# A change to a kernel

A Trainium2 kernel in raw Bass. Each change is traced through the code before it is run; then its result is given, and at the end why.

## The inputs

The reference program's inputs, by name, type and shape:

~~~text
x: float32 [8, 64, 512]
ctx_1024: float32 [8, 1601, 512]
mask_BxS2_bk0: bool [8, 1601]
L0_xattn_kv_gate: float32 []
L0_xattn_gamma_media: float32 [512]
L0_xattn_beta_media: float32 [512]
L0_xattn_gamma_lat: float32 [512]
L0_xattn_beta_lat: float32 [512]
L0_xattn_Wq: float32 [512, 512]
L0_xattn_Wk: float32 [512, 512]
L0_xattn_Wv: float32 [512, 512]
L0_xattn_Wout: float32 [512, 512]
L0_ffn_shared_w1: float32 [2048, 512]
L0_ffn_shared_w2: float32 [512, 2048]
L0_ffn_experts_w1: float32 [8, 2048, 512]
L0_ffn_experts_w2: float32 [8, 512, 2048]
L0_ffn_gate_w: float32 [8, 512]
~~~

## The kernel

This version passes the check below. Parts that the changes do not touch are left out, as marked.

~~~python
from contextlib import ExitStack
import concourse.bass as bass
from concourse import mybir
F32 = mybir.dt.float32
F16 = mybir.dt.float16
U8 = mybir.dt.uint8
U32 = mybir.dt.uint32
I32 = mybir.dt.int32
ALU = mybir.AluOpType
ACT = mybir.ActivationFunctionType
AX = mybir.AxisListType
P = 128
EPS = 1e-5
WEIGHT_SCALE = 256.0
UNSCALE = 1.0 / WEIGHT_SCALE
MASKED = -1e30
LOWEST = -3.0e38
def perceiver_kernel(nc, x, ctx_in, mask, kv_gate, gamma_media, beta_media, gamma_media_cols, gamma_lat, beta_lat,
                     wq, wk_t, wv, wout, w1, w2, gate_w_t, kv_latents, out):
    B, NQ, D = x.shape
    F = ctx_in.shape[1]
    HEADS = 8
    DH = D // HEADS
    DT = D // P
    TOK = B * NQ
    TT = TOK // P
    HQ_TILES = HEADS * NQ // P
    SCALE = float(DH) ** -0.5
    FULL = F // P
    REM = F - FULL * P
    MT = FULL + 1
    KT = MT + 1
    LAT = MT
    KEYS = F + NQ
    CHUNKS = 4
    CH = 416
    LAST = KEYS - (CHUNKS - 1) * CH
    LAST_MEDIA = LAST - NQ
    assert LAST <= 512 and FULL == 12 and DT == 4 and HQ_TILES == 4 and TT == 4
    es = ExitStack()
    first_half = ExitStack()
    with es:
        def keep(name, shape, dt):
            return es.enter_context(nc.sbuf_tensor(name, shape, dt))
        def sb(name, shape, dt):
            return first_half.enter_context(nc.sbuf_tensor(name, shape, dt))
        def sem(name):
            return es.enter_context(nc.semaphore(name))
        xres = keep("residual", [P, TT, D], F32)
        oT = [keep("heads_t_hi", [P, HQ_TILES, TOK], F16), keep("heads_t_lo", [P, HQ_TILES, TOK], F16)]
        ident = keep("ident", [P, P], F32)
        E = gate_w_t.shape[2]
        wo = [keep("wout_hi", [P, DT, D], F16), keep("wout_lo", [P, DT, D], F16)]
        gw = [keep("gate_w_hi", [P, DT, E], F16), keep("gate_w_lo", [P, DT, E], F16)]
        wo_f = sb("wout_f32", [P, DT, D], F32)
        gw_f = sb("gate_w_f32", [P, DT, E], F32)
# ... lines 57 to 65 stand in the diff
        qnow = [sb("q_now_hi", [P, HQ_TILES, P], F16), sb("q_now_lo", [P, HQ_TILES, P], F16)]
        mask_u8 = sb("mask_u8", [P, F], U8)
        mask_f = sb("mask_bias", [P, F], F32)
        gm_bc = sb("gamma_media_bc", [P, D], F32)
        bm_bc = sb("beta_media_bc", [P, D], F32)
        gm_col = sb("gamma_media_col", [P, DT], F32)
        gate_c = sb("kv_gate_col", [P, 1], F32)
        usb = sb("u_rows", [P, 2, D], F32)
        uT = [sb("u_cols_hi", [P, DT, P], F16), sb("u_cols_lo", [P, DT, P], F16)]
        stats = sb("stats", [P, MT, 6], F32)
        mv = sb("mean_var", [P, MT, 2], F32)
        rstd = sb("rstd", [P, MT], F32)
        half = sb("minus_half", [P, MT], F32)
        masked = sb("masked_bias", [P, 1], F32)
        bk = sb("beta_wk", [P, DT], F32)
        bkh = [sb("beta_wk_hi", [P, DT], F16), sb("beta_wk_lo", [P, DT], F16)]
        qb_all = sb("q_beta_all", [P, B * HQ_TILES], F32)
        qb_now = sb("q_beta_now", [P, HQ_TILES], F32)
# ... lines 84 to 86 left out
        unorm = sb("u_norm", [P, 4], F32)
        spare = sb("spare", [P, 1 + HQ_TILES * CHUNKS], F32)
        pool_spare = sb("pool_spare", [P, 1], F32)
        psim = [first_half.enter_context(nc.psum_tensor(f"p_sim{i}", [P, 512], F32)) for i in range(CHUNKS)]
        ptp = [first_half.enter_context(nc.psum_tensor(f"p_tp{i}", [P, 512], F32)) for i in range(2)]
        pum = first_half.enter_context(nc.psum_tensor("p_u_media", [P, 512], F32))
# ... lines 93 to 100 stand in the diff
        s_id, s_half, s_zero = sem("ident_ready"), sem("minus_half_ready"), sem("q_blockdiag_zeroed")
# ... lines 102 to 108 stand in the diff
        s_bk, s_qb, s_qbs = sem("beta_wk_ready"), sem("q_beta_product"), sem("q_beta_ready")
        s_wo, s_woh, s_wol = sem("wout_gate_w_loaded"), sem("wout_hi_ready"), sem("wout_lo_ready")
        s_ctx, s_mk = sem("ctx_loaded"), sem("mask_loaded")
        s_mc, s_mf = sem("mask_as_float"), sem("mask_ready")
        s_bs, s_ve, s_rd = sem("media_stats"), sem("media_var"), sem("media_rstd")
        s_norm = sem("media_normalised")
        s_nh, s_nl = sem("media_rows_hi_ready"), sem("media_rows_lo_ready")
# ... lines 116 to 134 left out
        def cells(t, last, tiles=range(KT)):
            return kept([r for k in tiles for r in AFTER[t].get(k, [])], last)
        def media_bank(t):
            return psim[3] if t == HQ_TILES - 1 else pum
        def rows(k):
            return P if k < FULL else (REM if k == FULL else NQ)
# ... lines 141 to 172 stand in the diff
            pool.dma_start(bl_bc, beta_lat.broadcast_to((P, D))).then_inc(s_aff, 16)
            pool.dma_start(gm_bc[:], gamma_media.broadcast_to((P, D))).then_inc(s_aff, 16)
# ... lines 175 to 180 stand in the diff
            pool.wait_ge(s_id, 1)
            pool.affine_select(out=ident[:], in_=ident[:], compare_op=ALU.not_equal, fill=1.0, base=0,
                               pattern=[[-1, P]], channel_multiplier=1).then_inc(s_id, 1)
            pool.wait_ge(s_half, 2)
# ... lines 185 to 190 stand in the diff
            def mask_bias(b1):
                pool.wait_ge(s_mk, b1 * 16)
                pool.tensor_tensor(pool_spare[:], masked[:], masked[:], ALU.add)
                pool.tensor_copy(mask_f[:], mask_u8[:]).then_inc(s_mc, 1)
                pool.wait_ge(s_mc, b1)
                pool.tensor_tensor(mask_f[:], mask_f[:], masked[:, 0:1].broadcast_to((P, F)), ALU.mult).then_inc(s_mf, 1)
            media_rstd(1)
            mask_bias(1)
            with pool.Fori(1, B) as b:
                media_rstd(b + 1)
                pool.wait_ge(s_sfree, CHUNKS * HQ_TILES * b)
                mask_bias(b + 1)
        @block.scalar
        def _(act):
            def split_hi(out_, in_, scale=1.0):
                return act.activation(out_, in_, ACT.Copy, scale=scale)
            act.wait_ge(s_wq, 16)
            split_hi(wqs[0], wq_f, WEIGHT_SCALE).then_inc(s_whi, 1)
            act.wait_ge(s_wk, 16)
# ... lines 210 to 215 stand in the diff
            act.wait_ge(s_zero, 1)
            for t in range(HQ_TILES):
                act.wait_ge(s_qp, t + 1)
                for i in range(2):
                    src = [*ptp, pum, pul][t][64 * i:64 * i + 64, :].rearrange("p (b n) -> p b n", n=NQ)
                    last = split_hi(qbd[0][64 * i:64 * i + 64, :, t, 64 * i:64 * i + 64], src, UNSCALE)
                last.then_inc(s_qhi, 1)
            rnd = [0]
            def take(kind, b):
                if kind[0] in "xq":
                    r = PREP.index(kind)
                    p, done = psim[r % 3], s_xhi
                    act.wait_ge(s_xp, NPREP * b + r + 1)
                else:
                    r = rnd[0]
                    rnd[0] += 1
                    p, done = ptp[r % 2], s_thi
                    act.wait_ge(s_tp, ROUNDS * b + r + 1)
                if kind[0] == "P":
                    dst = pT[kind[1] % 2][0]
                    if kind[2] < 3:
                        split_hi(dst[:, 4 * kind[2]:4 * kind[2] + 4, :], p[:].rearrange("p (k q) -> p k q", q=P)).then_inc(done, 1)
                    else:
                        split_hi(dst[0:REM, FULL, :], p[0:REM, 0:P])
                        split_hi(dst[0:NQ, LAT, :], p[0:NQ, P:2 * P]).then_inc(done, 1)
                elif kind[0] == "x":
# ... lines 242 to 245 left out
                    elif i == 12:
                        for dt in range(DT):
                            last = act.activation(xT[0][:, dt, FULL * P:F], p[:, dt * REM:(dt + 1) * REM], ACT.Copy,
                                                  scale=gm_col[:, dt:dt + 1])
                        last.then_inc(done, 1)
                    else:
                        split_hi(xT[0][:, :, F:KEYS], p[:].rearrange("p (t q) -> p t q", t=DT)[:, :, 0:NQ]).then_inc(done, 1)
                elif kind[0] == "q":
                    split_hi(qp[0][:, kind[1], :], p[:], UNSCALE).then_inc(done, 1)
                elif kind[0] == "U":
                    split_hi(uT[0][:], p[:].rearrange("p (t q) -> p t q", t=DT)).then_inc(done, 1)
# ... lines 257 to 261 left out
            def exponentials(t, b):
                act.wait_ge(s_rm, 4 * (HQ_TILES * b + t) + 4)
# ... lines 264 to 270 left out
            def row_high(b, first):
                act.wait_ge(s_norm, MT * (b + 1))
                act.wait_ge(s_ctx, 48 * (b + 1))
                if not first:
                    act.wait_ge(s_pv, HQ_TILES * b)
                for k in range(KT):
                    n = NQ if k == LAT else P
                    split_hi(xn[0][0:n, k, :], xs[0:n, k, :]).then_inc(s_nh, 1)
            def batch(b, first, last):
                row_high(b, first)
                if not first:
# ... lines 282 to 284 left out
                if not first:
# ... lines 286 to 290 left out
                if last:
                    act.wait_ge(s_wo, 32)
                    split_hi(wo[0][:], wo_f[:], WEIGHT_SCALE).then_inc(s_woh, 1)
                    split_hi(gw[0][:], gw_f[:], WEIGHT_SCALE).then_inc(s_woh, 1)
# ... lines 295 to 305 left out
            with act.Fori(1, B - 1) as b:
                batch(b, False, False)
            batch(B - 1, False, True)
            take(("U", 3), B - 1)
            take(("V", 3), B - 1)
        @block.vector
# ... lines 312 to 319 stand in the diff
                for t in range(TT):
                    last = dve.bn_stats(stats[:, t, :], src[:, t, :])
                last.then_inc(s_st, 1)
                dve.wait_ge(s_st, 3 * rep + 1)
                if rep:
                    dve.wait_ge(s_rs, 1)
# ... lines 326 to 329 left out
                dve.tensor_scalar(mv[:, 0:TT, 1], mv[:, 0:TT, 1], EPS, None, ALU.add).then_inc(s_st, 1)
                dve.wait_ge(s_rs, rep + 1)
                for t in range(TT):
                    last = dve.tensor_scalar(lat[:, t, :], src[:, t, :], mv[:, t, 0:1], rstd[:, t:t + 1], ALU.subtract, ALU.mult)
                last.then_inc(s_lr, 1)
                dve.wait_ge(s_lr, rep + 1)
            dve.wait_ge(s_aff, 96)
            for t in range(TT):
                last = dve.tensor_tensor(lat[:, t, :], lat[:, t, :], gl_bc, ALU.mult)
            last.then_inc(s_lr, 1)
# ... lines 340 to 378 stand in the diff
                    return
                last.then_inc(s_bs, 1)
                dve.wait_ge(s_bs, 2 * b1 - 1)
                dve.tensor_copy(spare[:, 0:1], stats[:, MT - 1, 0:1])
                for k in range(MT):
                    last = dve.bn_aggr(mv[:, k, :], stats[:, k, :])
                last.then_inc(s_bs, 1)
                dve.wait_ge(s_bs, 2 * b1)
                dve.tensor_scalar(mv[:, :, 1], mv[:, :, 1], EPS, None, ALU.add).then_inc(s_ve, 1)
            def queries(b):
                for h in range(2):
                    last = dve.tensor_copy(qnow[h][:], qbd[h][:, bass.ds(b, 1), :, :].rearrange("p o t q -> p (o t) q"))
                last.then_inc(s_qn, 1)
            rnd = [0]
            def take(kind, b):
                if kind[0] in "xq":
                    r = PREP.index(kind)
                    p, done = psim[r % 3], s_xfree
                    dve.wait_ge(s_xhi, NPREP * b + r + 1)
                else:
                    r = rnd[0]
                    rnd[0] += 1
                    p, done = ptp[r % 2], s_tfree
                    dve.wait_ge(s_thi, ROUNDS * b + r + 1)
                if kind[0] == "P":
                    hi, lo = pT[kind[1] % 2]
                    if kind[2] < 3:
                        s = slice(4 * kind[2], 4 * kind[2] + 4)
                        split_lo(lo[:, s, :], p[:].rearrange("p (k q) -> p k q", q=P), hi[:, s, :]).then_inc(done, 1)
                    else:
                        split_lo(lo[0:REM, FULL, :], p[0:REM, 0:P], hi[0:REM, FULL, :])
                        split_lo(lo[0:NQ, LAT, :], p[0:NQ, P:2 * P], hi[0:NQ, LAT, :]).then_inc(done, 1)
                elif kind[0] == "x":
                    i = kind[1]
                    if i < 12:
                        s = slice((i // 4) * 512, (i // 4) * 512 + 512)
                        split_lo(xT[1][:, i % 4, s], p[:], xT[0][:, i % 4, s], gm_col[:, i % 4:i % 4 + 1]).then_inc(done, 1)
                    elif i == 12:
# ... lines 417 to 420 left out
                    else:
                        split_lo(xT[1][:, :, F:KEYS], p[:].rearrange("p (t q) -> p t q", t=DT)[:, :, 0:NQ],
                                 xT[0][:, :, F:KEYS]).then_inc(done, 1)
                elif kind[0] == "q":
                    split_lo(qp[1][:, kind[1], :], p[:], qp[0][:, kind[1], :], UNSCALE).then_inc(done, 1)
                elif kind[0] == "U":
                    split_lo(uT[1][:], p[:].rearrange("p (t q) -> p t q", t=DT), uT[0][:]).then_inc(done, 1)
# ... lines 428 to 433 left out
            def chunk_max(t, c, b):
                dve.wait_ge(s_sim, CHUNKS * (HQ_TILES * b + t) + c + 1)
                dve.tensor_copy(spare[:, 1 + CHUNKS * t + c:2 + CHUNKS * t + c], psim[c][:, 0:1])
                m = LAST_MEDIA if c == CHUNKS - 1 else CH
                lo = c * CH
                ins = dve.tensor_tensor_reduce(probs[t % 2][:, lo:lo + m], psim[c][:, 0:m], mask_f[:, lo:lo + m], SCALE, LOWEST,
                                               ALU.add, ALU.max, cmax[:, t % 2, c:c + 1])
                if c == CHUNKS - 1:
                    ins = dve.tensor_scalar(probs[t % 2][:, F:KEYS], psim[c][:, m:m + NQ], SCALE, LOWEST, ALU.mult, ALU.max,
                                            accum_out=cmax[:, t % 2, 4:5])
                ins.then_inc(s_sfree, 1)
            def row_max(t, b):
                n = 4 * (HQ_TILES * b + t)
                c, m = cmax[:, t % 2, :], rmax[:, t % 2, :]
                dve.wait_ge(s_sfree, CHUNKS * (HQ_TILES * b + t) + CHUNKS)
                dve.tensor_reduce(m[:, 0:1], c[:, 0:4], AX.X, ALU.max).then_inc(s_rm, 1)
                dve.wait_ge(s_rm, n + 1)
                dve.scalar_tensor_tensor(m[:, 1:2], m[:, 0:1], qb_now[:, t:t + 1], c[:, 4:5], ALU.add, ALU.max).then_inc(s_rm, 1)
                dve.wait_ge(s_rm, n + 2)
                dve.tensor_scalar(m[:, 2:3], m[:, 1:2], -1.0, None, ALU.mult).then_inc(s_rm, 1)
                dve.tensor_tensor(m[:, 3:4], qb_now[:, t:t + 1], m[:, 1:2], ALU.subtract).then_inc(s_rm, 1)
            def attended(t, b):
                n = 6 * (HQ_TILES * b + t)
                s = rsum[:, t % 2, :]
                dve.tensor_tensor(unorm[:, 0:1], s[:, 0:1], s[:, 1:2], ALU.add).then_inc(s_u, 1)
# ... lines 459 to 461 left out
                dve.tensor_tensor(unorm[:, 2:3], unorm[:, 1:2], s[:, 0:1], ALU.mult).then_inc(s_u, 1)
                dve.wait_ge(s_pv, HQ_TILES * b + t + 1)
                dve.scalar_tensor_tensor(usb[:, 0, :], media_bank(t)[:], unorm[:, 1:2], gm_bc[:], ALU.mult, ALU.mult).then_inc(s_u, 1)
                dve.wait_ge(s_u, n + 4)
                dve.scalar_tensor_tensor(usb[:, 1, :], bm_bc[:], unorm[:, 2:3], usb[:, 0, :], ALU.mult, ALU.add).then_inc(s_u, 1)
                dve.wait_ge(s_u, n + 5)
                dve.scalar_tensor_tensor(usb[:, 0, :], pul[:], unorm[:, 1:2], usb[:, 1, :], ALU.mult, ALU.add).then_inc(s_u, 1)
            def row_low(tiles, b):
                for k in tiles:
                    n = NQ if k == LAT else P
                    dve.wait_ge(s_nh, KT * b + k + 1)
                    dve.tensor_tensor(xn[1][0:n, k, :], xs[0:n, k, :], xn[0][0:n, k, :], ALU.subtract).then_inc(s_nl, 1)
            def normalise(tiles, n):
                dve.wait_ge(s_rd, n)
# ... lines 476 to 486 stand in the diff
                dve.tensor_copy(qb_now[:], qb_all[:, bass.ds(b * HQ_TILES, HQ_TILES)]).then_inc(s_qbn, 1)
                dve.wait_ge(s_mf, b + 1)
                for c in range(CHUNKS):
                    chunk_max(0, c, b)
                    if c < 3:
# ... lines 492 to 495 left out
                if not first:
                    rnd[0] = ROUNDS - 2
                    take(("U", 3), b - 1)
                row_low(range(11, KT), b)
                chunk_max(1, 0, b)
                chunk_max(1, 1, b)
                if not first:
# ... lines 503 to 513 left out
                else:
                    dve.wait_ge(s_woh, 2)
                    for dt in range(DT):
                        split_lo(wo[1][:, dt, :], wo_f[:, dt, :], wo[0][:, dt, :], WEIGHT_SCALE)
                    split_lo(gw[1][:], gw_f[:], gw[0][:], WEIGHT_SCALE).then_inc(s_wol, 1)
                attended(0, b)
                for c in range(CHUNKS):
# ... lines 521 to 531 left out
                for c in range(CHUNKS):
                    chunk_max(3, c, b)
                    if not last and c < 2:
                        normalise(range(2 * c, 2 * c + 2), b + 2)
# ... lines 536 to 540 left out
                for r in cells(2, last):
                    take(r, b + 1 if r[0] in "xq" else b)
                    if r in NORMALISED_AFTER and not last:
                        normalise(NORMALISED_AFTER[r], b + 2)
# ... lines 545 to 547 left out
            NORMALISED_AFTER = {("P", 2, 2): range(4, 6), ("x", 0): range(6, 8), ("x", 2): range(8, 10), ("P", 2, 3): range(10, 12),
                                ("V", 1): range(12, MT)}
            batch(0, True, False)
            with dve.Fori(1, B - 1) as b:
                batch(b, False, False)
            batch(B - 1, False, True)
            attended(3, B - 1)
            take(("U", 3), B - 1)
            take(("V", 3), B - 1)
        @block.tensor
        def _(pe):
            def product(out_, lhs, rhs, first, last):
                pe.matmul(out_, lhs[0], rhs[0], start=first, stop=False)
                pe.matmul(out_, lhs[0], rhs[1], start=False, stop=False)
                return pe.matmul(out_, lhs[1], rhs[0], start=False, stop=last)
            pe.wait_ge(s_id, 2)
            pe.wait_ge(s_lat, TT)
            for dt in range(DT):
                for t in range(TT):
                    last = pe.transpose(psim[dt][:, t * P:(t + 1) * P], lat[:, t, dt * P:(dt + 1) * P], ident[:])
                last.then_inc(s_ltp, 1)
            pe.wait_ge(s_wlo, 1)
            pe.wait_ge(s_llo, DT)
            for t in range(HQ_TILES):
                for dt in range(DT):
# ... lines 573 to 585 stand in the diff
                if kind[0] in "xq":
                    r = PREP.index(kind)
                    p, done = psim[r % 3], s_xp
                    if r >= 3:
                        pe.wait_ge(s_xfree, NPREP * b + r - 2)
                    elif not (isinstance(b, int) and b == 0):
                        pe.wait_ge(s_sfree, CHUNKS * (HQ_TILES * b - 1) + r + 1)
                else:
                    r = rnd[0]
                    rnd[0] += 1
                    p, done = ptp[r % 2], s_tp
                    if not (isinstance(b, int) and b == 0 and r < 2):
                        pe.wait_ge(s_tfree, ROUNDS * b + r - 1)
                if kind[0] == "P":
                    t, g = kind[1], kind[2]
                    if g == 0:
                        pe.wait_ge(s_exp, HQ_TILES * b + t + 1)
                    tiles = range(4 * g, 4 * g + 4) if g < 3 else (FULL, LAT)
                    for i, k in enumerate(tiles):
                        n = rows(k)
                        c = k * P if k < LAT else F
                        last = pe.transpose(p[0:n, i * P:(i + 1) * P], probs[t % 2][:, c:c + n], ident[:])
                elif kind[0] == "x":
                    i = kind[1]
                    if i < 12:
                        if i % 4 == 0:
                            pe.wait_ge(s_norm, MT * b + 4 * (i // 4) + 4)
                        for j in range(4):
                            last = pe.transpose(p[:, j * P:(j + 1) * P], xs[:, (i // 4) * 4 + j, (i % 4) * P:(i % 4 + 1) * P], ident[:])
                    else:
                        k, n = (FULL, REM) if i == 12 else (LAT, P)
                        pe.wait_ge(s_norm, MT * (b + 1)) if i == 12 else pe.wait_ge(s_ctx, 48 * (b + 1))
                        for dt in range(DT):
                            last = pe.transpose(p[:, dt * n:(dt + 1) * n], xs[0:n, k, dt * P:(dt + 1) * P], ident[0:n, 0:n])
                elif kind[0] == "q":
                    dt = kind[1]
                    pe.wait_ge(s_qn, b + 1)
                    for t in range(HQ_TILES):
                        last = product(p[:, t * P:(t + 1) * P], [w[:, t, dt * P:(dt + 1) * P] for w in wk], [q[:, t, :] for q in qnow], True, True)
                elif kind[0] == "U":
                    u_round[kind[1]] = r
                    pe.wait_ge(s_u, 6 * (HQ_TILES * b + kind[1]) + 6)
                    for dt in range(DT):
# ... lines 629 to 634 stand in the diff
                last.then_inc(done, 1)
                return r
# ... lines 637 to 643 stand in the diff
                    last = product(psim[c][:, 0:n], [q[:, dt, t * P:(t + 1) * P] for q in qp],
                                   [v[:, dt, c * CH:c * CH + n] for v in xT], dt == 0, dt == DT - 1)
                last.then_inc(s_sim, 1)
            def attend(t, k, b):
                if k == 0:
                    if t == HQ_TILES - 1:
                        pe.wait_ge(s_sfree, CHUNKS * (HQ_TILES * b + t) + CHUNKS)
                    elif not (isinstance(b, int) and b == 0 and t == 0):
                        pe.wait_ge(s_u, 6 * (HQ_TILES * b + t) - 2)
                    if t == 0:
                        pe.wait_ge(s_nl, KT * (b + 1))
                if k == LAT and not (isinstance(b, int) and b == 0 and t == 0):
                    pe.wait_ge(s_u, 6 * (HQ_TILES * b + t))
                if k % 4 == 0:
                    pe.wait_ge(s_tfree, ROUNDS * b + p_rounds[t][k // 4] + 1)
                n = rows(k)
                o = pul if k == LAT else media_bank(t)
                last = product(o[:], [q[0:n, k, :] for q in pT[t % 2]], [v[0:n, k, :] for v in xn],
# ... lines 662 to 671 stand in the diff
                        attend(t, k, b)
                        for r in cells(t, last, [k]):
                            n = give(r, b + 1 if r[0] in "xq" else b)
                            if r[0] == "P":
                                p_rounds[r[1]].append(n)
                pe.wait_ge(s_xfree, NPREP * (b + 1))
                for c in range(CHUNKS):
                    scores(0, c, b)
                if not first:
                    rnd[0] = ROUNDS - 2
                    give(("U", 3), b - 1)
                for c in range(CHUNKS):
                    scores(1, c, b)
                    if c == 1:
                        if not first:
# ... lines 687 to 693 left out
                for t in (1, 2):
                    for c in range(CHUNKS):
# ... lines 696 to 702 left out
            with pe.Fori(1, B - 1) as b:
                batch(b, False, False)
            batch(B - 1, False, True)
            give(("U", 3), B - 1)
            give(("V", 3), B - 1)
        first_half.close()
        second_half(nc, es, xres, oT, ident, wo, gw, s_wol, w1, w2, out)
def second_half(nc, es, xres, oT, ident, wo, gw, s_wol, w1, w2, out):
    TT, D = xres.shape[1], xres.shape[2]
    DT = D // P
    TOK = TT * P
    NQ = P // 2
    NSETS, NJ, _, _, HC = w1.shape
# ... lines 716 to 718 left out
    def sb(name, shape, dt):
        return es.enter_context(nc.sbuf_tensor(name, shape, dt))
    def sem(name):
        return es.enter_context(nc.semaphore(name))
# ... lines 723 to 759 left out
    before = sb("before", [P, P], F16)
# ... lines 761 to 792 left out
    s_half, s_zero, s_iota = sem("minus_half2_ready"), sem("self_probs_zeroed"), sem("iota_ready")
# ... lines 794 to 805 left out
    s_wlo = [sem(f"w{k + 1}_lo_ready") for k in range(2)]
# ... lines 807 to 837 left out
    def _(sp):
        def load(s, j, first):
            sets = slice(s, s + 1) if isinstance(s, int) else bass.ds(s, 1)
            for k, w in enumerate((w1, w2)):
                if not first:
                    sp.wait_ge(s_wh[k], NJ * s + j - 1)
                    sp.wait_ge(s_wlo[k], NJ * s + j - 1)
                sp.dma_start(wst[k][j % 2][:], w[sets, j].rearrange("o p t h -> p (o t) h")).then_inc(s_wl[k][j % 2], 16)
# ... lines 846 to 850 left out
        for i in range(TT):
            sp.wait_ge(s_ye, i + 1)
            sp.dma_start(out.rearrange("b n d -> (b n) d")[i * P:(i + 1) * P, :], x2[:, i, :]).then_inc(s_out, 16)
        sp.wait_ge(s_out, 16 * TT)
    @block.gpsimd
    def _(pool):
# ... lines 857 to 866 left out
        def block_(e, k, n, parity, prefetch):
# ... lines 868 to 871 left out
            pool.tensor_tensor(slot_now[:], slot[:, :, experts].rearrange("p t o -> p (t o)"),
                               block_start[:, ks].broadcast_to((P, TT)), ALU.subtract).then_inc(s_sn, 1)
# ... lines 874 to 882 left out
    def _(act):
# ... lines 884 to 895 left out
        act.wait_ge(s_zero, 1)
# ... lines 897 to 907 left out
        def hidden(j):
            for ht in range(HT):
# ... lines 910 to 913 left out
                act.activation(hf[:, ht % 2, :], pb[4 + ht % 2][:], ACT.Silu, scale=UNSCALE).then_inc(s_hf, 1)
# ... lines 915 to 936 left out
        def block_(e, k, n, parity, prefetch):
# ... lines 938 to 941 left out
            def silu(j):
# ... lines 943 to 945 left out
                act.activation(bf[:, j % 2, :], pb[4 + j % 2][:], ACT.Silu, scale=UNSCALE).then_inc(s_bf, 1)
# ... lines 947 to 966 left out
    def _(dve):
        def low(s, j, k, parity, chunk):
            hi, lo = split_weights(parity, chunk, k)
            dve.wait_ge(s_wh[k], NJ * s + j + 1)
            for t in range(4):
                last = dve.scalar_tensor_tensor(lo[:, t, :], wst[k][j % 2][:, t, :], WEIGHT_SCALE, hi[:, t, :], ALU.mult, ALU.subtract)
            last.then_inc(s_wlo[k], 1)
        dve.memset(pbd, 0.0).then_inc(s_zero, 1)
# ... lines 975 to 982 left out
        def layernorm(src, dst, ready, n, done, make):
            for i in range(TT):
                make(i)
                dve.wait_ge(ready, i + 1)
                last = dve.bn_stats(stats[:, i, :], src[:, i, :])
# ... lines 988 to 993 left out
            dve.tensor_scalar(mv[:, :, 1], mv[:, :, 1], EPS, None, ALU.add).then_inc(s_st, 1)
            dve.wait_ge(s_rs, n + 1)
            for i in range(TT):
                dve.tensor_scalar(dst[:, i, :], src[:, i, :], mv[:, i, 0:1], rstd[:, i:i + 1],
                                  ALU.subtract, ALU.mult).then_inc(done, 1)
        def add_projected(i):
            dve.wait_ge(s_y, i + 1)
            dve.scalar_tensor_tensor(x1[:, i, :], pb[i][:], UNSCALE, xres[:, i, :], ALU.mult, ALU.add).then_inc(s_x1, 1)
        def add_attended(i):
            dve.wait_ge(s_so, i + 1)
            dve.tensor_tensor(x2[:, i, :], pb[4 + i][:], x1[:, i, :], ALU.add).then_inc(s_x2, 1)
        layernorm(x1, x2n, s_x1, 0, s_n2, add_projected)
        low(0, 0, 0, 0, 0)
        for i in range(TT):
            dve.wait_ge(s_ss, i + 1)
            for b in range(2):
                r = slice(NQ * b, NQ * b + NQ)
                last = dve.tensor_reduce(smax[r, i:i + 1], pb[i][r, r], AX.X, ALU.max, negate=True)
            last.then_inc(s_mx, 1)
# ... lines 1013 to 1019 stand in the diff
        for i in range(TT):
            c = slice(i * P, (i + 1) * P)
            dve.wait_ge(s_h3, i + 1)
            dve.tensor_tensor(x3T[1][:, :, c], pb[i][:].rearrange("p (t q) -> p t q", q=P), x3T[0][:, :, c], ALU.subtract).then_inc(s_l3, 1)
        def hidden(j):
            for ht in range(HT):
                n = HT * j + ht
                dve.wait_ge(s_hf, n + 1)
                if j >= 2:
                    dve.wait_ge(s_yp, TT * (j - 1))
# ... lines 1030 to 1040 stand in the diff
            dve.max(top[:, i, :], logits[:, i, :]).then_inc(s_g2, 1)
        for i in range(TT):
            dve.wait_ge(s_g2, i + 1)
            dve.max_index(topi[:, i, :], top[:, i, :], logits[:, i, :]).then_inc(s_g3, 1)
            dve.tensor_tensor(gate[:, i, 0:1], top[:, i, 1:2], top[:, i, 0:1], ALU.subtract).then_inc(s_gt, 1)
        dve.wait_ge(s_g3, TT)
# ... lines 1047 to 1054 left out
        dve.tensor_tensor(chosen[:], hot[0][:], hot[1][:], ALU.add).then_inc(s_rt, 1)
# ... lines 1056 to 1058 left out
        for i in range(TT):
            dve.wait_ge(s_r3h, i + 1)
            dve.tensor_tensor(x3r[1][:, i, :], x3n[:, i, :], x3r[0][:, i, :], ALU.subtract).then_inc(s_r3l, 1)
        dve.wait_ge(s_ge, 1)
        dve.tensor_scalar(gate[:, :, 2], gate[:, :, 1], 1.0, None, ALU.add).then_inc(s_g4, 1)
# ... lines 1064 to 1066 left out
        dve.tensor_tensor(gate[:, :, 2], gate[:, :, 3], gate[:, :, 1], ALU.mult).then_inc(s_g4, 1)
        dve.wait_ge(s_g4, 4)
        for i in range(TT):
            last = dve.tensor_scalar(first_gate[:, i, :], hot[0][:, i, :], gate[:, i, 3:4], None, ALU.mult)
        last.then_inc(s_g5, 1)
        dve.wait_ge(s_g5, 1)
        for i in range(TT):
            last = dve.scalar_tensor_tensor(gates[:, i, :], hot[1][:, i, :], gate[:, i, 2:3], first_gate[:, i, :], ALU.mult, ALU.add)
# ... lines 1075 to 1078 left out
        dve.tensor_tensor(gsplit[:, :, :, 1], gates[:], gsplit[:, :, :, 0], ALU.subtract).then_inc(s_g5, 1)
        low(0, 2, 0, 0, 0)
        dve.wait_ge(s_rk, 1)
        dve.scalar_tensor_tensor(rank1[:], p_t[:, 0:TT * E].rearrange("p (t e) -> p t e", e=E), 1.0, chosen[:], ALU.add, ALU.mult).then_inc(s_rt, 1)
        dve.wait_ge(s_rt, 4)
        dve.tensor_scalar(slot[:], rank1[:], -1.0, None, ALU.add).then_inc(s_rt, 1)
        counts = p_t[0:1, TT * E:(TT + 1) * E]
        dve.tensor_copy(table[0:1, 0:E], counts)
        dve.tensor_scalar(run[:, 3, PAD:], counts, P + 0.5, 1.0, ALU.is_gt, ALU.add).then_inc(s_rt, 1)
        for i, k in enumerate((2, 3)):
            dve.wait_ge(s_rt, 6 + i)
            dst = run[:, 2 if k == 2 else 0, PAD:]
            dve.scalar_tensor_tensor(dst, counts, k * P + 0.5, run[:, 3 if k == 2 else 2, PAD:], ALU.is_gt, ALU.add).then_inc(s_rt, 1)
        for i in range(3):
            a, b = i % 2, (i + 1) % 2
            dve.wait_ge(s_rt, 8 + i)
            dve.tensor_tensor(run[:, b, PAD:], run[:, a, PAD:], run[:, a, PAD - (1 << i):PAD + E - (1 << i)], ALU.add).then_inc(s_rt, 1)
# ... lines 1096 to 1107 left out
        def y_low(n):
            dve.wait_ge(s_yh, n + 1)
            dve.scalar_tensor_tensor(yb[1][:], p_y[:], gslot[:, 0:1], yb[0][:], ALU.mult, ALU.subtract).then_inc(s_yl, 1)
        def block_(e, k, n, parity, prefetch):
# ... lines 1112 to 1115 left out
            def hidden_low(j):
                dve.wait_ge(s_bhh, n * NJ + (j + 1))
                dve.tensor_tensor(bT[1][:, j, :], bf[:, j % 2, :], bT[0][:, j, :], ALU.subtract).then_inc(s_bl, 1)
# ... lines 1119 to 1136 left out
        for i in range(TT):
            dve.wait_ge(s_yp, NJ * TT + i + 1)
            dve.scalar_tensor_tensor(x2[:, i, :], pb[i][:], UNSCALE, x2[:, i, :], ALU.mult, ALU.add).then_inc(s_ye, 1)
    @block.tensor
    def _(pe):
        def product(out_, lhs, rhs, first, last):
            pe.matmul(out_, lhs[0], rhs[0], start=first, stop=False)
            pe.matmul(out_, lhs[0], rhs[1], start=False, stop=False)
            return pe.matmul(out_, lhs[1], rhs[0], start=False, stop=last)
# ... lines 1146 to 1174 left out
        def hidden(j):
            pe.wait_ge(s_wlo[0], j + 1)
# ... lines 1177 to 1184 left out
        def output(j):
            pe.wait_ge(s_wlo[1], j + 1)
# ... lines 1187 to 1222 left out
        def block_(e, k, n, parity, prefetch):
            def b_hidden(j):
                if isinstance(k, int):
                    pe.wait_ge(s_wlo[0], (e + 1) * NJ + (j + 1))
# ... lines 1227 to 1234 left out
            def b_output(j):
                if isinstance(k, int):
                    pe.wait_ge(s_wlo[1], (e + 1) * NJ + (j + 1))
# ... lines 1238 to 1266 left out
def kernel(x, ctx_1024, mask_BxS2_bk0, L0_xattn_kv_gate, L0_xattn_gamma_media, L0_xattn_beta_media, L0_xattn_gamma_lat,
# ... lines 1268 to 1274 left out
    def given(name, a):
        arrays[name] = np.ascontiguousarray(a)
        return nc.dram_tensor(name, arrays[name].shape, mybir.dt.from_np(arrays[name].dtype), kind="ExternalInput").ap()
    D = x.shape[2]
    DT = D // P
    HC = 512
    w1 = np.concatenate([np.asarray(L0_ffn_shared_w1)[None], np.asarray(L0_ffn_experts_w1)])
    w2 = np.concatenate([np.asarray(L0_ffn_shared_w2)[None], np.asarray(L0_ffn_experts_w2)])
    sets, hidden, _ = w1.shape
# ... lines 1284 to 1288 left out
    perceiver_kernel(
        nc,
        x=given("x", np.asarray(x)),
        ctx_in=given("ctx", np.asarray(ctx_1024)),
        mask=given("mask", np.asarray(mask_BxS2_bk0)),
# ... lines 1294 to 1306 left out
        kv_latents=nc.dram_tensor("kv_latents", (x.shape[0] * x.shape[1], D), F32, kind="Internal").ap(),
# ... lines 1308 to 1311 left out
~~~

## The check

Each version is built for the chip and then run in the instruction-level simulator with its race detector on. The run must end, and the outputs must be finite and agree with the reference within bounds. A version can fail by a data race, a semaphore race, a deadlock, NaN or inf, wrong values, a read of memory that it has not written, or a refusal by the build. The simulator fills memory that was never written with NaN and refuses most reads of bytes that still belong to an earlier tile. The race detector takes semaphore waits and drains, with what follows from them, as order. Queue order serves between TensorE's matmuls and transposes, except in the row-tile case below; on another engine it does not order a compute instruction's write after an earlier compute instruction's read, whatever the distance. It also counts as data races, when nothing orders them, two engines on one PSUM bank and 32-partition quadrant, reads included; two matmuls from different row tiles of one tiling mode into one bank and quadrant; and two Pool instructions in which different Q7 cores both read or both write the same 16 partitions, the cores being counted from each operand's start partition. A wait on an engine's compute instruction covers its earlier compute instructions. Most reads of SBUF or PSUM bytes last written under another tensor's name are refused, padding included.

## Change 1, to the kernel above

~~~diff
--- before.py
+++ after.py
@@ -57,9 +57,13 @@
         xs = sb("media_f32", [P, KT, D], F32)
         xn = [sb("media_rows_hi", [P, KT, D], F16), sb("media_rows_lo", [P, KT, D], F16)]
         xT = [sb("media_cols_hi", [P, DT, KEYS + 1], F16), sb("media_cols_lo", [P, DT, KEYS + 1], F16)]
-        probs = [sb(f"probs{i}", [P, KEYS], F32) for i in range(2)]
-        pT = [[sb(f"probs_t{i}_{h}", [P, KT, P], F16) for h in ("hi", "lo")] for i in range(2)]
-        qp = [sb("q_keyspace_hi", [P, DT, 512], F16), sb("q_keyspace_lo", [P, DT, 512], F16)]
+        probs_all = sb("probs", [P, 2 * KEYS], F32)
+        probs = [probs_all[:, i * KEYS:(i + 1) * KEYS] for i in range(2)]
+        pT_all = sb("probs_t", [P, 4 * KT * P], F16)
+        pT = [[pT_all[:, (2 * i + h) * KT * P:(2 * i + h + 1) * KT * P].rearrange("p (k q) -> p k q", q=P) for h in range(2)]
+              for i in range(2)]
+        qp_all = sb("q_keyspace", [P, 2 * DT * 512], F16)
+        qp = [qp_all[:, h * DT * 512:(h + 1) * DT * 512].rearrange("p (t q) -> p t q", q=512) for h in range(2)]
         wk = [sb("wk_t_hi", [P, DT, D], F16), sb("wk_t_lo", [P, DT, D], F16)]
         wvs = [sb("wv_hi", [P, DT, D], F16), sb("wv_lo", [P, DT, D], F16)]
         qbd = [sb("q_blockdiag_hi", [P, B, HQ_TILES, P], F16), sb("q_blockdiag_lo", [P, B, HQ_TILES, P], F16)]
@@ -93,8 +97,11 @@
         pul = first_half.enter_context(nc.psum_tensor("p_u_latent", [P, 512], F32))
         lat = xT[0][:, :, :].rearrange("p a b -> p (a b)").bitcast(F32)[:, 0:TT * D].rearrange("p (t d) -> p t d", t=TT)
         kvl = xT[1][:, :, :].rearrange("p a b -> p (a b)").bitcast(F32)[:, 0:TT * D].rearrange("p (t d) -> p t d", t=TT)
-        wq_f, wk_f, wv_f = xs[:, 0:4, :], xs[:, 4:8, :], xs[:, 8:12, :]
-        gl_bc, bl_bc = xs[:, 12, :], xs[:, 13, :]
+        wq_f = pT_all[:].bitcast(F32)[:, 0:DT * D].rearrange("p (t d) -> p t d", t=DT)
+        wk_f = probs_all[:, 0:DT * D].rearrange("p (t d) -> p t d", t=DT)
+        wv_f = qp_all[:].bitcast(F32).rearrange("p (t d) -> p t d", t=DT)
+        gl_bc = pT_all[:].bitcast(F32)[:, DT * D:(DT + 1) * D]
+        bl_bc = probs_all[:, DT * D:(DT + 1) * D]
         latT = [xn[h][:, 0:4, :] for h in range(2)]
         wqs = [xn[h][:, 4:8, :] for h in range(2)]
         s_xin, s_aff, s_wq, s_wk, s_wv = sem("x_loaded"), sem("affine_loaded"), sem("wq_loaded"), sem("wk_loaded"), sem("wv_loaded")
@@ -102,7 +109,8 @@
         s_st = sem("setup_stats")
         s_rs, s_lr, s_bt, s_qbn = sem("setup_rstd"), sem("latents_step"), sem("beta_step"), sem("q_beta_now_ready")
         s_lat = sem("latents_ready")
-        s_kvst = sem("kv_latents_stored")
+        s_kvl, s_kvst = sem("kv_latents_ready"), sem("kv_latents_stored")
+        s_xz = sem("media_padding_zeroed")
         s_whi, s_wlo = sem("weights_hi"), sem("weights_lo")
         s_ltp, s_lhi, s_llo = sem("latents_transposed"), sem("latents_t_hi"), sem("latents_t_lo")
         s_qp, s_qhi, s_qlo = sem("q_product"), sem("q_hi"), sem("q_lo")
@@ -141,32 +149,37 @@
         block = first_half.enter_context(nc.Block())
         @block.sync
         def _(sp):
+            def one(b):
+                return bass.ds(b, 1) if not isinstance(b, int) else slice(b, b + 1)
+            def load_media(b):
+                sp.dma_start(xs[:, 0:FULL, :], ctx_in[one(b), 0:FULL * P, :].rearrange("o (t p) d -> p (o t) d", p=P)).then_inc(s_ctx, 16)
+                sp.dma_start(xs[0:REM, FULL, :], ctx_in[one(b), FULL * P:F, :].rearrange("o p d -> (o p) d")).then_inc(s_ctx, 16)
+            def load_latents(b):
+                rows_of_b = kv_latents.rearrange("(b n) d -> b n d", n=NQ)[one(b), :, :]
+                sp.dma_start(xs[0:NQ, LAT, :], rows_of_b.rearrange("o p d -> (o p) d")).then_inc(s_ctx, 16)
+            def load_mask(b):
+                sp.dma_start(mask_u8[:, :], mask[one(b), :].broadcast_to((P, F))).then_inc(s_mk, 16)
             sp.dma_start(xres[:], x.rearrange("b n d -> (b n) d").rearrange("(t p) d -> p t d", p=P)).then_inc(s_xin, 16)
             sp.dma_start(wq_f, wq.rearrange("(t p) n -> p t n", p=P)).then_inc(s_wq, 16)
+            sp.wait_ge(s_xz, 1)
+            load_media(0)
             sp.dma_start(wk_f, wk_t.rearrange("(t p) n -> p t n", p=P)).then_inc(s_wk, 16)
             sp.dma_start(wv_f, wv.rearrange("(t p) n -> p t n", p=P)).then_inc(s_wv, 16)
-            sp.wait_ge(s_lat, 2 * TT)
+            load_mask(0)
+            sp.wait_ge(s_kvl, TT)
             sp.dma_start(kv_latents.rearrange("(t p) d -> p t d", p=P), kvl).then_inc(s_kvst, 16)
             sp.wait_ge(s_kvst, 16)
-            def load_batch(b, first):
-                if first:
-                    sp.wait_ge(s_whi, 3)
-                    sp.wait_ge(s_wlo, 3)
-                    sp.wait_ge(s_bk, 1)
-                else:
-                    sp.wait_ge(s_nh, KT * b)
-                    sp.wait_ge(s_nl, KT * b)
-                    sp.wait_ge(s_mf, b)
-                bs = bass.ds(b, 1) if not isinstance(b, int) else slice(b, b + 1)
-                sp.dma_start(xs[:, 0:FULL, :], ctx_in[bs, 0:FULL * P, :].rearrange("o (t p) d -> p (o t) d", p=P)).then_inc(s_ctx, 16)
-                sp.dma_start(xs[0:REM, FULL, :], ctx_in[bs, FULL * P:F, :].rearrange("o p d -> (o p) d")).then_inc(s_ctx, 16)
-                sp.dma_start(xs[0:NQ, LAT, :], kv_latents.rearrange("(b n) d -> b n d", n=NQ)[bs, :, :].rearrange("o p d -> (o p) d")).then_inc(s_ctx, 16)
-                sp.dma_start(mask_u8[:, :], mask[bs, :].broadcast_to((P, F))).then_inc(s_mk, 16)
-            load_batch(0, True)
+            sp.wait_ge(s_ctx, 32)
+            load_latents(0)
             sp.dma_start(wo_f[:], wout.rearrange("(t p) n -> p t n", p=P)).then_inc(s_wo, 16)
             sp.dma_start(gw_f[:], gate_w_t).then_inc(s_wo, 16)
             with sp.Fori(1, B) as b:
-                load_batch(b, False)
+                sp.wait_ge(s_nh, KT * b)
+                sp.wait_ge(s_nl, KT * b)
+                sp.wait_ge(s_mf, b)
+                load_media(b)
+                load_latents(b)
+                load_mask(b)
         @block.gpsimd
         def _(pool):
             pool.dma_start(gl_bc, gamma_lat.broadcast_to((P, D))).then_inc(s_aff, 16)
@@ -175,6 +188,7 @@
             pool.dma_start(bm_bc[:], beta_media.broadcast_to((P, D))).then_inc(s_aff, 16)
             pool.dma_start(gm_col[:], gamma_media_cols).then_inc(s_aff, 16)
             pool.dma_start(gate_c[:], kv_gate.broadcast_to((P, 1))).then_inc(s_aff, 16)
+            pool.memset(xs[:, FULL:KT, :], 0.0).then_inc(s_xz, 1)
             pool.memset(ident[:], 0.0).then_inc(s_id, 1)
             pool.memset(masked[:], MASKED).then_inc(s_half, 1)
             pool.memset(half[:], -0.5).then_inc(s_half, 1)
@@ -185,6 +199,9 @@
             for n in range(2):
                 pool.wait_ge(s_st, 3 * (n + 1))
                 pool.tensor_tensor(rstd[:, 0:TT], mv[:, 0:TT, 1], half[:, 0:TT], ALU.pow).then_inc(s_rs, 1)
+                if n == 0:
+                    pool.memset(qbd[0][:], 0.0)
+                    pool.memset(qbd[1][:], 0.0).then_inc(s_zero, 1)
             def media_rstd(n):
                 pool.wait_ge(s_ve, n)
                 pool.tensor_tensor(rstd[:], mv[:, :, 1], half[:], ALU.pow).then_inc(s_rd, 1)
@@ -210,6 +227,10 @@
             split_hi(wk[0][:], wk_f, WEIGHT_SCALE).then_inc(s_whi, 1)
             act.wait_ge(s_wv, 16)
             split_hi(wvs[0][:], wv_f, WEIGHT_SCALE).then_inc(s_whi, 1)
+            act.wait_ge(s_aff, 96)
+            for t in range(TT):
+                act.wait_ge(s_lat, t + 1)
+                split_hi(kvl[:, t, :], lat[:, t, :], gate_c[:, 0:1]).then_inc(s_kvl, 1)
             for dt in range(DT):
                 act.wait_ge(s_ltp, dt + 1)
                 split_hi(latT[0][:, dt, :], psim[dt][:]).then_inc(s_lhi, 1)
@@ -312,8 +333,6 @@
         def _(dve):
             def split_lo(out_, in_, hi, scale=1.0):
                 return dve.scalar_tensor_tensor(out_, in_, scale, hi, ALU.mult, ALU.subtract)
-            dve.memset(qbd[0][:], 0.0)
-            dve.memset(qbd[1][:], 0.0).then_inc(s_zero, 1)
             dve.wait_ge(s_xin, 16)
             n = 0
             for rep, src in ((0, xres), (1, lat)):
@@ -340,39 +359,14 @@
             dve.wait_ge(s_lr, 3)
             for t in range(TT):
                 dve.tensor_tensor(lat[:, t, :], lat[:, t, :], bl_bc, ALU.add).then_inc(s_lat, 1)
-            dve.wait_ge(s_lat, TT)
-            for t in range(TT):
-                dve.tensor_scalar(kvl[:, t, :], lat[:, t, :], gate_c[:, 0:1], None, ALU.mult).then_inc(s_lat, 1)
-            for n, (w, f) in enumerate(((wqs, wq_f), (wk, wk_f), (wvs, wv_f))):
-                dve.wait_ge(s_whi, n + 1)
+            def weight_low(n, w, f):
+                dve.wait_ge(s_whi, n)
                 for dt in range(DT):
                     last = split_lo(w[1][:, dt, :], f[:, dt, :], w[0][:, dt, :], WEIGHT_SCALE)
                 last.then_inc(s_wlo, 1)
-            for t in range(DT):
-                last = dve.tensor_tensor_reduce(usb[:, 0, :] if t % 2 == 0 else usb[:, 1, :], wk_f[:, t, :], bm_bc[:], 1.0, 0.0, ALU.mult, ALU.add, bk[:, t:t + 1])
-                last.then_inc(s_bt, 1)
-                dve.wait_ge(s_bt, t + 1)
-            dve.tensor_copy(bkh[0][:], bk[:]).then_inc(s_bt, 1)
-            dve.wait_ge(s_bt, DT + 1)
-            dve.memset(xs[:, FULL:KT, :], 0.0).then_inc(s_bt, 1)
-            dve.tensor_tensor(bkh[1][:], bk[:], bkh[0][:], ALU.subtract).then_inc(s_bk, 1)
-            for dt in range(DT):
-                dve.wait_ge(s_lhi, dt + 1)
-                split_lo(latT[1][:, dt, :], psim[dt][:], latT[0][:, dt, :]).then_inc(s_llo, 1)
-            for t in range(HQ_TILES):
-                dve.wait_ge(s_qhi, t + 1)
-                for i in range(2):
-                    s = slice(64 * i, 64 * i + 64)
-                    src = [*ptp, pum, pul][t][s, :].rearrange("p (b n) -> p b n", n=NQ)
-                    last = split_lo(qbd[1][s, :, t, s], src, qbd[0][s, :, t, s], UNSCALE)
-                last.then_inc(s_qlo, 1)
-            dve.wait_ge(s_qlo, HQ_TILES)
-            dve.wait_ge(s_qb, 1)
-            dve.tensor_scalar(qb_all[:], psim[0][:, 0:B * HQ_TILES], SCALE, None, ALU.mult).then_inc(s_qbs, 1)
-            dve.wait_ge(s_qbs, 1)
             def media_stats(b1, tiles):
                 if 0 in tiles:
-                    dve.wait_ge(s_ctx, 48 * b1)
+                    dve.wait_ge(s_ctx, 32 if isinstance(b1, int) else 48 * b1)
                 for k in tiles:
                     last = dve.bn_stats(stats[:, k, :], xs[:, k, :])
                 if MT - 1 not in tiles:
@@ -476,11 +470,37 @@
                 for k in tiles:
                     dve.tensor_scalar(xs[:, k, :], xs[:, k, :], mv[:, k, 0:1], rstd[:, k:k + 1],
                                       ALU.subtract, ALU.mult).then_inc(s_norm, 1)
+            weight_low(1, wqs, wq_f)
+            for dt in range(DT):
+                dve.wait_ge(s_lhi, dt + 1)
+                split_lo(latT[1][:, dt, :], psim[dt][:], latT[0][:, dt, :]).then_inc(s_llo, 1)
             media_stats(1, range(MT))
+            weight_low(2, wk, wk_f)
+            normalise(range(0, 4), 1)
+            for t in range(HQ_TILES):
+                dve.wait_ge(s_qhi, t + 1)
+                for i in range(2):
+                    s = slice(64 * i, 64 * i + 64)
+                    src = [*ptp, pum, pul][t][s, :].rearrange("p (b n) -> p b n", n=NQ)
+                    last = split_lo(qbd[1][s, :, t, s], src, qbd[0][s, :, t, s], UNSCALE)
+                last.then_inc(s_qlo, 1)
+                normalise(range(4 + 3 * t, min(7 + 3 * t, MT)), 1) if t < 3 else None
+            dve.wait_ge(s_qlo, HQ_TILES)
             queries(0)
-            normalise(range(MT), 1)
+            dve.wait_ge(s_kvst, 16)
             for r in PREP:
                 take(r, 0)
+            for t in range(DT):
+                last = dve.tensor_tensor_reduce(usb[:, t % 2, :], wk_f[:, t, :], bm_bc[:], 1.0, 0.0, ALU.mult, ALU.add, bk[:, t:t + 1])
+                last.then_inc(s_bt, 1)
+                dve.wait_ge(s_bt, t + 1)
+            dve.tensor_copy(bkh[0][:], bk[:]).then_inc(s_bt, 1)
+            dve.wait_ge(s_bt, DT + 1)
+            dve.tensor_tensor(bkh[1][:], bk[:], bkh[0][:], ALU.subtract).then_inc(s_bk, 1)
+            weight_low(3, wvs, wv_f)
+            dve.wait_ge(s_qb, 1)
+            dve.tensor_scalar(qb_all[:], psim[3][:, 0:B * HQ_TILES], SCALE, None, ALU.mult).then_inc(s_qbs, 1)
+            dve.wait_ge(s_qbs, 1)
             def batch(b, first, last):
                 if not first:
                     attended(3, b - 1)
@@ -573,13 +593,6 @@
                     last = product([*ptp, pum, pul][t][:], [w[:, dt, t * P:(t + 1) * P] for w in wqs],
                                    [l[:, dt, :] for l in latT], dt == 0, dt == DT - 1)
                 last.then_inc(s_qp, 1)
-            pe.wait_ge(s_bk, 1)
-            pe.wait_ge(s_qlo, HQ_TILES)
-            for b in range(B):
-                for t in range(HQ_TILES):
-                    n = b * HQ_TILES + t
-                    last = product(psim[0][:, n:n + 1], [q[:, b, t, :] for q in qbd], [v[:, t:t + 1] for v in bkh], True, True)
-            last.then_inc(s_qb, 1)
             rnd = [0]
             u_round = {}
             def give(kind, b):
@@ -629,6 +642,8 @@
                         last = pe.transpose(p[:, dt * P:(dt + 1) * P], usb[:, 0, dt * P:(dt + 1) * P], ident[:])
                 else:
                     t = kind[1]
+                    if isinstance(b, int) and b == 0 and t == 0:
+                        pe.wait_ge(s_wlo, 3)
                     pe.wait_ge(s_tfree, ROUNDS * b + u_round[t] + 1)
                     for dt in range(DT):
                         last = product(p[:, 0:P], [w[:, dt, t * P:(t + 1) * P] for w in wvs], [u[:, dt, :] for u in uT], dt == 0, dt == DT - 1)
@@ -637,7 +652,9 @@
             def scores(t, c, b):
                 if t > 0:
                     pe.wait_ge(s_sfree, CHUNKS * (HQ_TILES * b + t - 1) + c + 1)
-                elif c == CHUNKS - 1 and not (isinstance(b, int) and b == 0):
+                elif c == CHUNKS - 1 and isinstance(b, int) and b == 0:
+                    pe.wait_ge(s_qbs, 1)
+                elif c == CHUNKS - 1:
                     pe.wait_ge(s_u, 6 * HQ_TILES * b - 2)
                 n = LAST if c == CHUNKS - 1 else CH
                 for dt in range(DT):
@@ -662,10 +679,16 @@
                                k in (0, LAT), k in (FULL, LAT))
                 if k == LAT:
                     last.then_inc(s_pv, 1)
-            pe.wait_ge(s_wlo, 3)
-            pe.wait_ge(s_qbs, 1)
+            pe.wait_ge(s_wlo, 2)
             for r in PREP:
                 give(r, 0)
+            pe.wait_ge(s_bk, 1)
+            pe.wait_ge(s_qlo, HQ_TILES)
+            for b in range(B):
+                for t in range(HQ_TILES):
+                    n = b * HQ_TILES + t
+                    last = product(psim[3][:, n:n + 1], [q[:, b, t, :] for q in qbd], [v[:, t:t + 1] for v in bkh], True, True)
+            last.then_inc(s_qb, 1)
             def batch(b, first, last):
                 def attend_all(t):
                     for k in range(KT):
@@ -1013,7 +1036,6 @@
         for i in range(TT):
             dve.wait_ge(s_ex, i + 1)
             dve.reciprocal(srec[:, i:i + 1], ssum[:, i:i + 1]).then_inc(s_rc, 1)
-        for i in range(TT):
             dve.wait_ge(s_rc, i + 1)
             dve.tensor_scalar(pbd[:, i, :], pbd[:, i, :], srec[:, i:i + 1], None, ALU.mult).then_inc(s_pn, 1)
         layernorm(x2, x3n, s_x2, 1, s_n3, add_attended)
@@ -1030,11 +1052,11 @@
                 dve.tensor_copy(hT[j % 2][0][:, ht, :], hf[:, ht % 2, :]).then_inc(s_hh, 1)
                 dve.wait_ge(s_hh, n + 1)
                 dve.tensor_tensor(hT[j % 2][1][:, ht, :], hf[:, ht % 2, :], hT[j % 2][0][:, ht, :], ALU.subtract).then_inc(s_hl, 1)
-        low(0, 0, 1, 0, 0)
+        low(0, 1, 0, 0, 1)
         dve.wait_ge(s_lg, 1)
         dve.tensor_scalar(logits[:], p_y[:, 0:TT * E].rearrange("p (t e) -> p t e", e=E), UNSCALE, None, ALU.mult).then_inc(s_g1, 1)
         hidden(0)
-        low(0, 1, 0, 0, 1)
+        low(0, 0, 1, 0, 0)
         low(0, 1, 1, 0, 1)
         for i in range(TT):
             dve.wait_ge(s_g1, 1)
~~~

### Trace

1. Hunks in order.
   - Allocation: `probs`, `pT` and `qp` become slices of `probs_all`, `pT_all` and `qp_all`.
   - Staging: `wq_f` and `gl_bc` move to `pT_all`, `wk_f` and `bl_bc` to `probs_all`, `wv_f` to `qp_all`.
   - Semaphores: `s_kvl` and `s_xz` are new.
   - SP: media loads early, latents after `s_kvst`.
   - Pool: zeroes the `xs` padding and `qbd`.
   - ACT: makes `kvl`.
   - DVE setup: reordered, with `weight_low(1..3)`, statistics, PREP, then `bk`, wv low and `qb`.
   - PE: the `qb` product moves to `psim[3]` after PREP; waits on `s_wlo` and `s_qbs` change.
   - Second half: one loop is merged and the `low` calls are reordered.

2. Sizes. KT = 14, so `pT_all` holds 4*14*128 = 7168 fp16 = 3584 fp32, and `wq_f` (2048) plus `gl_bc` (512) needs 2560. `probs_all` holds 2*KEYS fp32 with KEYS at least 1600, so 3200 or more against 2560. `qp_all` holds 4096 fp16 = 2048 fp32, exactly `wv_f`. All fit inside their tensors, and every access runs under the same tensor's name.

3. Padding of `xs`. Pool's `memset(xs[:, FULL:KT, :])` raises `s_xz`, and SP waits for it before `load_media(0)`. DVE waits for `s_ctx` 32 in `media_stats(1)`. Could a third increment fill that count? SP itself runs `wait_ge(s_ctx, 32)` before `load_latents(0)`, so both media loads have landed by then. Tile 12 is normalised while the latents land in tile 13, which is disjoint.

4. `kvl` and `lat`. ACT waits for `s_aff` 96 (six DMAs of 16) and for `s_lat` t+1, then writes `kvl` in `xT[1]`. SP waits for `s_kvl` 4 and stores it. DVE overwrites `xT[1]` in PREP only after `dve.wait_ge(s_kvst, 16)`. ACT later overwrites `lat` in `xT[0]`. Is that ordered after its own reads? DVE's `s_lhi` waits cover the earlier `kvl` instructions, PE waits for `s_llo`, and ACT's `s_xp` wait carries this back. Ordered.

5. `qbd`. Pool zeroes it and raises `s_zero` on the second memset; ACT waits for that before its high halves, and DVE follows `s_qhi`. A wait on the second memset covers the first. Pool is not held up here by anything that needs `s_zero`.

6. Statistics buffers. Setup reads `mv` and `rstd` before `s_lr`, whose waits precede `media_stats(1)`. Pool's `media_rstd(1)` follows `s_ve`, and `normalise` waits for `s_rd` 1, which also orders the in-place write of `xs` after `bn_stats`.

7. `wq_f` and `gl_bc`. DVE's last reads are `lat * gl_bc` and `weight_low(1, wqs, wq_f)`. `pT` is first written by a "P" take in batch 0, far behind `s_wlo` and the PREP chain. No overlap in time.

8. `wk_f`. It is read by `weight_low(2, wk, wk_f)` and, after PREP, by four `tensor_tensor_reduce` instructions with `s_bt` waits. `probs` is first written by `chunk_max(0, 0, 0)` in batch 0, after those waits. `usb[:, t % 2, :]` is reused only behind `s_bt`. The bytes survive long enough.

9. `wv_f`. Does it survive to its last read?
   - The last read is `weight_low(3, wvs, wv_f)`, placed after `for r in PREP: take(r, 0)`.
   - `if kind[0] in "xq": r = PREP.index(kind)` requires the "q" kinds to be in PREP, so those takes run in this loop.
   - For a "q" kind ACT does `split_hi(qp[0][:, kind[1], :], p[:], UNSCALE)` and DVE does `split_lo(qp[1][:, kind[1], :], ...)`.
   - `qp[0]` is fp16 elements 0..2047 of `qp_all`, the bytes of `wv_f` tiles 0 and 1. `qp[1]` is elements 2048..4095, tiles 2 and 3. With `kind[1]` running over dt 0..3 every byte of `wv_f` is overwritten.

10. Is this a race or a definite order?
    - ACT's own read of `wv_f` (third `s_whi`) lies before its `s_lhi` instructions, which DVE waits for and PE follows through `s_llo`, so ACT's later write follows.
    - DVE waits for `s_xhi` before each q take, so ACT's writes precede the late read. DVE's own writes are covered by the later `s_bt` waits.
    - `weight_low(3)` waits only for `s_whi` 3, long met.
    The accesses are ordered on every schedule, in the wrong sense: the low half is formed from query data.

11. Effect. The instruction computes 256*f - hi, with f now a pair of fp16 query values seen as one fp32. For a query magnitude near 0.35 (top half about 0x35xx) the fp32 exponent field is 0x6B, about 2^-20, so lo is close to -hi. `product` adds lhs[0]*rhs[0] and lhs[1]*rhs[0], so the wv projection nearly cancels. Could fp16 overflow? That needs a top half near 0x4380, magnitude 3.75 or more. All values read were written. The low half is wrong in all four dt tiles, and "V" waits for `s_wlo` 3 and consumes them.

12. PE side. The `qb` product waits for `s_bk` and `s_qlo`; PREP uses `psim[0..2]`, and `psim[3]` was last read by the latent low split behind `s_llo`. `scores(0, 3, 0)` waits for `s_qbs`, so DVE's read of `psim[3]` is finished. DVE produces `s_bk` before it waits for `s_qb`, so no cycle appears.

13. Second half. The merged reciprocal loop keeps each `s_rc` i+1 wait. `low(0, 1, 0, 0, 1)` now waits for `s_wh[0]` 2 ahead of `hidden(0)`. ACT's order of those splits is left out, so a hang there cannot be settled.

14. Forecast. The overwritten `wv_f` is certain and precedes the first value projection. No earlier race, unwritten read or build refusal appears in the printed lines. The low halves of wv become garbage, so the attention output should be finite and wrong. Inf through fp16 overflow, and the unseen ACT order, are the lesser alternatives.

Verdict before the run: it gives wrong values (chance of passing: 4 in 100).

### Result

The version failed with a data race.

~~~text
RaceCondition: Single-core race (core 0)
READ(media_f32) without proper synchronization with prior op WRITE(media_f32) that updates ctx_loaded to 64, but this READ only waited on ctx_loaded >= 48. The prior op is SDMA packets on HWDGE queue of SP (qSPDynamicHW) engines 0,1,2,3,4,5,6,7,8,9,10,11,12,13,14,15 (#11 on engine 0).
Prior Instruction I-81 :  SP DMACopy out=[dt.float32@media_f32_set:[[7168, 128], [512, 12], [1, 512]], R64[SP_bcreg0_lo:SP_bcreg0_hi]] in=[dt.float32@ctx_set:R[SP_tmp_79][[512, 128], [65536, 12], [1, 512]], R64[SP_bcreg0_lo:SP_bcreg0_hi]] queue=qSPDynamicHW mode=Copy oob_is_err=True cce_op=AluOpType.bypass single_packet=False ant_dge_precooked=True  update:S[ctx_loaded]+=16
Current Instruction I-1008 : DVE BNStats wait:S[ctx_loaded]>=32 out=[dt.float32@stats_set:[[78, 128], [1, 6]]] in=[dt.float32@media_f32_set:[[7168, 128], [1, 512]]] 
~~~

## Trying a fix

The message puts I-1008, the DVE `bn_stats` of `xs` tile 0 with wait 32, against SP's I-81, the loop's `load_media(b)` for batch 1. That load raises `ctx_loaded` from 48 to 64; DVE is ordered only after 48. The changed line `32 if isinstance(b1, int) else 48 * b1` means the setup call. `batch(0, True, False)`, though, also has an integer b, and its statistics call, likely `media_stats(b + 2, ...)` like the printed `normalise`, passes 2 and gets 32 instead of 96. Testing `b1 == 1` as well mends every such call and keeps the early start. Separately, steps 9 and 10 hold: PREP overwrites `wv_f` before `weight_low(3)`. That call must precede `queries(0)`, whose `s_qn` orders the first q write.

~~~diff
--- before.py
+++ after.py
@@ -367,5 +367,5 @@
             def media_stats(b1, tiles):
                 if 0 in tiles:
-                    dve.wait_ge(s_ctx, 32 if isinstance(b1, int) else 48 * b1)
+                    dve.wait_ge(s_ctx, 32 if isinstance(b1, int) and b1 == 1 else 48 * b1)
                 for k in tiles:
                     last = dve.bn_stats(stats[:, k, :], xs[:, k, :])
@@ -487,4 +487,5 @@
                 normalise(range(4 + 3 * t, min(7 + 3 * t, MT)), 1) if t < 3 else None
             dve.wait_ge(s_qlo, HQ_TILES)
+            weight_low(3, wvs, wv_f)
             queries(0)
             dve.wait_ge(s_kvst, 16)
@@ -498,5 +499,4 @@
             dve.wait_ge(s_bt, DT + 1)
             dve.tensor_tensor(bkh[1][:], bk[:], bkh[0][:], ALU.subtract).then_inc(s_bk, 1)
-            weight_low(3, wvs, wv_f)
             dve.wait_ge(s_qb, 1)
             dve.tensor_scalar(qb_all[:], psim[3][:, 0:B * HQ_TILES], SCALE, None, ALU.mult).then_inc(s_qbs, 1)
~~~

Batch 1's statistics now wait for 96, the full count of both batches, as before the change. The moved `weight_low(3)` reads `wv_f` intact; `s_qn`, `s_xp` and `s_xhi` carry its reads ahead of the q writes, and `s_whi` 3 needs nothing later from DVE. The main risk is the second half: `low(0, 1, 0, 0, 1)` now precedes `hidden(0)`, and a deadlock follows if ACT splits that chunk only after its own `hidden(0)`. Chance of passing: 79 in 100.

The patched version passed the check.

The run confirms that the patched version, which was not run on a chip, passes. The patch cures the race by giving batch 1's statistics their full count. Moving `weight_low(3, wvs, wv_f)` was not tested alone; it gives up the change's placement of that split after PREP. "That call must precede `queries(0)`" is stricter than the code requires: while `wv_f` shares `qp_all`, the call's reads must be ordered before the first q write, and a place before `queries(0)` is enough for that. The `b + 2` argument was a guess at a left-out line, as was the feared ACT order; no deadlock came.

## Why change 1 failed

The rule that decides the case is in the Trainium skill's page "DMA: Bandwidth & Descriptors": only a DMA's full completion increment shows that its data has landed. A count that earlier loads have already met says nothing of a later one. Before the change `48 * b1` asked for every load up to and including the batch whose rows were read, whether b1 was an int or a register. The repair keeps 32 only where SP itself waits for 32 before the third load. A chip could take statistics of old, normalised or half-loaded rows; this was not tried on a chip.

The trace in hindsight. Step 3 is true as far as it goes: "DVE waits for `s_ctx` 32 in `media_stats(1)`". It is incomplete, because it tested the first call and did not ask which other calls pass an int b1. Printed lines show that there is one: `batch(0, True, False)` passes an int, its `normalise(NORMALISED_AFTER[r], b + 2)` waits for `s_rd` 2, and Pool's `media_rstd(b + 1)` needs `s_ve` 2 for that. Statistics for batch 1 are thus taken inside the int-traced batch. Step 14's "No earlier race" falls with it.

Steps 9 and 10 stand on the code, but the wrong values they forecast were not run to their outcome, since the race stopped the version first. The patched version lacks that second fault: `weight_low(3, wvs, wv_f)` reads `wv_f` before `queries(0)` lets the "q" takes begin.

To carry over. When a wait's count is chosen by `isinstance(b, int)`, list every call traced with a Python int, peeled first batches included, and compute the count each one needs.
